# A change to a kernel

A Trainium2 kernel in raw Bass. Each change is traced through the code before it is run; then its result is given, and at the end why.

## The inputs

From the reference program:

~~~python
kernel_name = 'mk_macaron_d1_jaxref_r8_0da64a'
_drawn_inputs = setup_inputs
def setup_inputs(seed: int=0):
    np.random.seed(seed)
    _w = jnp.asarray
    def _L0_attn_setup():
        import jax, jax.numpy as jnp
        import numpy as np
        BATCH, SEQ, D_EMBED, N_HEADS, D_HEAD = (1, 256, 128, 16, 64)
        MASK_VAL = 10000000000.0
        key = jax.random.key(seed)
        ks = jax.random.split(key, 5)
        s = 1.0 / np.sqrt(D_EMBED).astype(np.float32)
        return {'x': jax.random.normal(ks[0], (BATCH, SEQ, D_EMBED), jnp.float32), 'W_Q': jax.random.normal(ks[1], (N_HEADS, D_HEAD, D_EMBED), jnp.float32) * s, 'W_K': jax.random.normal(ks[2], (N_HEADS, D_HEAD, D_EMBED), jnp.float32) * s, 'W_V': jax.random.normal(ks[3], (N_HEADS, D_HEAD, D_EMBED), jnp.float32) * s, 'W_O': jax.random.normal(ks[4], (N_HEADS, D_EMBED, D_HEAD), jnp.float32) * s}
    _L0_attn_in = _L0_attn_setup()
    def _L0_ffn_setup():
        import jax, jax.numpy as jnp
        import numpy as np
        NEG_INF = jnp.float32(-1000000000.0)
        def _router(x, Wr, br, top_k=2):
            logits = jnp.einsum('bsd,de->bse', x, Wr) + br
            _, top_idx = jax.lax.top_k(logits, top_k)
            num_experts = logits.shape[-1]
            mask = jnp.any(top_idx[..., None] == jnp.arange(num_experts), axis=-2)
            sparse_logits = jnp.where(mask, logits, NEG_INF)
            weights = jax.nn.softmax(sparse_logits, axis=-1)
            return (weights, top_idx, mask)
        key = jax.random.key(seed)
        ks = jax.random.split(key, 8)
        B, S, D, E, H = (4, 256, 128, 8, 512)
        sd = 1.0 / np.sqrt(D)
        sh = 1.0 / np.sqrt(H)
        x = jax.random.normal(ks[0], (B, S, D), dtype=jnp.float32)
        Wr = jax.random.normal(ks[1], (D, E), dtype=jnp.float32) * sd
        br = jnp.zeros((E,), dtype=jnp.float32)
        W1 = jax.random.normal(ks[2], (E, D, H), dtype=jnp.float32) * sd
        b1 = jnp.zeros((E, H), dtype=jnp.float32)
        W2 = jax.random.normal(ks[3], (E, H, D), dtype=jnp.float32) * sh
        b2 = jnp.zeros((E, D), dtype=jnp.float32)
        return {'x': x, 'Wr': Wr, 'br': br, 'W1': W1, 'b1': b1, 'W2': W2, 'b2': b2}
    _L0_ffn_in = _L0_ffn_setup()
    _d = {'L0_attn_x': _L0_attn_in['x'], 'L0_attn_W_Q': _L0_attn_in['W_Q'], 'L0_attn_W_K': _L0_attn_in['W_K'], 'L0_attn_W_V': _L0_attn_in['W_V'], 'L0_attn_W_O': _L0_attn_in['W_O'], 'L0_ffn_Wr': _L0_ffn_in['Wr'], 'L0_ffn_br': _L0_ffn_in['br'], 'L0_ffn_W1': _L0_ffn_in['W1'], 'L0_ffn_b1': _L0_ffn_in['b1'], 'L0_ffn_W2': _L0_ffn_in['W2'], 'L0_ffn_b2': _L0_ffn_in['b2']}
    _x0 = _d['L0_attn_x']
    _d['L0_attn_x'] = jax.random.normal(jax.random.fold_in(jax.random.key(seed), 1), (8, 512, 128), dtype=_x0.dtype)
    del _x0
    return _d
def setup_inputs(seed=0):
    import zlib
    import numpy as np
    out = dict(_drawn_inputs(seed))
    spreads = {'L0_ffn_br': (0.0, 0.1), 'L0_ffn_b1': (0.0, 0.1), 'L0_ffn_b2': (0.0, 0.1)}
    factors = {}
    for name, (base, spread) in spreads.items():
        noise = np.random.default_rng([zlib.crc32(name.encode()), seed]).standard_normal(out[name].shape)
        drawn = base * np.exp(spread * noise) if base else spread * noise
        out[name] = jnp.asarray(drawn.astype(out[name].dtype))
    for name, factor in factors.items():
        out[name] = (out[name] * factor).astype(out[name].dtype)
    return out
~~~

## The kernel

This version passes the check below. Parts that the changes do not touch are left out, as marked.

~~~python
import concourse.bass as bass
from concourse import mybir
from contextlib import ExitStack
def macaron_block_kernel(
    nc: bass.Bass,
    x: bass.AP,
    w_q: bass.AP,
    w_k: bass.AP,
    w_v: bass.AP,
    w_o: bass.AP,
    w_r: bass.AP,
    b_r: bass.AP,
# ... lines 13 to 17 left out
):
# ... lines 19 to 25 left out
    P = 128
    BATCH, SEQ, D = x.shape
# ... lines 28 to 33 left out
    EXPERTS, _, HIDDEN = w_1.shape
# ... lines 35 to 39 left out
    R = 2
    TS = R * P
    ROW = D + 16
    TOK, BEST, GATE1, STEP = range(D, D + 4)
    EARLY = 8
    NTS = [0, (TOP * TOKENS + EXPERTS * (TS - 1)) // TS]
    def full_tiles(batches):
        return -(-(TOP * batches * SEQ - EXPERTS * (TS - 1)) // TS)
    def whole_by(batches):
        return -(-(TOP * batches * SEQ - EARLY * P - EXPERTS * (TS - 1)) // TS)
    SEEN = range(3, 7)
    ORDERED = whole_by(SEEN[-1])
    UNITS_LEFT = (TOP * TOKENS - EARLY * P + EXPERTS * (P - 1)) // P
    LATE_HALVES = EXPERTS + 1 if (UNITS_LEFT - EXPERTS) % 2 else EXPERTS
    LAST_FULL = (UNITS_LEFT - LATE_HALVES) // 2 - ORDERED
    FIRST_NEEDED = EXPERTS - 2
    LAST_KINDS = [0] * FIRST_NEEDED + [1] * FIRST_NEEDED + [1] * (LATE_HALVES - FIRST_NEEDED) + [0] * (LAST_FULL - FIRST_NEEDED)
    HALVES = [1] * EARLY + [0] * ORDERED + LAST_KINDS
    NTS[0] = len(HALVES)
    FIRST = [0, NTS[0]]
    RESULTS = [sum(P if h else TS for h in HALVES[:n]) for n in range(NTS[0] + 1)]
    assert TOP * 2 * SEQ - EXPERTS * (P - 1) > (EARLY - 1) * P and whole_by(SEEN[0]) > 0
    LANDED = {0: 2, EARLY: SEEN[0], **{EARLY + whole_by(b - 1): b for b in SEEN[1:]}, EARLY + ORDERED: BATCH}
    def half(f, n):
        return f == 0 and HALVES[n] == 1
    def halved(c):
        return c < NTS[0] and HALVES[c] == 1
    def side(f, n):
        return (n + (1 - f) * (NTS[0] - 1)) % 2
    def ring_slot(c):
        return c % RING[0] if c < NTS[0] else (c - NTS[0]) % RING[1]
    def last_user(c):
        return max([b for b in range(c) if ring_slot(b) == ring_slot(c)], default=None)
    def landed(c):
        return 16 * sum(ring_slot(b) == ring_slot(c) for b in range(c + 1))
    def splits(c):
        return sum(not half(0, n) for n in range(min(c, NTS[0]))) + max(0, c - NTS[0])
    UNITS = [(0, range(0, 2)), (0, range(2, 5)), (0, range(5, BATCH)), *((1, range(b, b + 1)) for b in range(BATCH))]
    U1 = 3
    TABLES = [[(0, EARLY, range(0, 2)), (EARLY, EARLY + ORDERED, range(2, SEEN[-1])), (EARLY + ORDERED, NTS[0], range(SEEN[-1], BATCH))],
              [(0, full_tiles(6), range(0, 6)), (full_tiles(6), full_tiles(7), range(6, 7)), (full_tiles(7), NTS[1], range(7, BATCH))]]
    TURNS = [(), ()]
    FIRST_DONE = TABLES[0][2][0] + 2 * FIRST_NEEDED
    assert SEQ == 2 * TS and FIRST_DONE < NTS[0]
    def done_after(b):
# ... lines 85 to 97 stand in the diff
            return ctx.enter_context(nc.sbuf_tensor(name, shape, dt))
        def sem(name):
            return ctx.enter_context(nc.semaphore(name))
        ident = sb("ident", [P, P])
        causal = sb("causal", [P, SEQ])
        before_bf = sb("before_bf", [P, P], bf16)
        ones_bf = sb("ones_bf", [P, P], bf16)
        ones = sb("ones", [P, P])
        wq_hi, wk_hi, wv_hi = (sb(f"w{n}_hi", [D, PAIRS * P], fp32r) for n in "qkv")
        wq_lo, wk_lo, wv_lo = (sb(f"w{n}_lo", [D, PAIRS * P], fp32r) for n in "qkv")
        wo_t = sb("wo_t", [P, PAIRS * D])
        w2_sb = sb("w2_sb", [P, EXPERTS * CHUNKS * D])
        b1_t = sb("b1_t", [P, EXPERTS * CHUNKS])
        b2_bc = sb("b2_bc", [P, EXPERTS, D])
        wr_sb = sb("wr_sb", [D, EXPERTS])
        br_bc = sb("br_bc", [P, EXPERTS])
        xg = [sb(f"xg{i}", [P, R * ROW])[:, :] for i in range(RING[1])]
        w1_raw = [sb(f"w1_raw{i}", [D, HIDDEN])[:, :] for i in range(RING[1])]
        xr1 = [sb(f"xr1_{i}", [P, QT, ROW])[:, :, :] for i in range(2)]
        xh = [sb(f"xh{i}", [D, P]) for i in range(2)]
        y_sb = [sb(f"y_sb{i}", [P, R, D]) for i in range(YRING)]
        class Lots:
            def __init__(self, name, columns):
                self.columns, self.used = columns, 0
                self.t = sb(name, [P, columns])
            def __call__(self, columns):
                self.used += columns
                assert self.used <= self.columns
                return self.t[:, self.used - columns:self.used]
        xs = sb("xs", [P, TILES, D])
        lot = Lots("arena", 11776)
        xr0 = lot(TILES * ROW).rearrange("p (t d) -> p t d", t=TILES)
        b2g = [[lot(R * D).rearrange("p (r d) -> p r d", r=R) for i in range(4)]]
        lot.used = 0
        b2g.append([lot(R * D).rearrange("p (r d) -> p r d", r=R) for i in range(4)])
        lot.used = 0
        P_COL = [0, P, 3 * P, 6 * P]
        PT_COL = [0, 4 * P, 7 * P, 9 * P]
        probs = [[lot(10 * P) for h in range(2)] for i in range(2)]
        probs_t = lot(20 * P)
        v_sb = [lot(QT * 4 * P).rearrange("p (k m) -> p k m", k=QT) for i in range(2)]
        lot.used -= 2 * QT * 4 * P
        behind_h_t = lot.used + 2 * CHUNKS * TS
        h_t = [lot(CHUNKS * TS).rearrange("p (k m) -> p k m", k=CHUNKS) for i in range(2)]
        free = [*range(4 * R * D, behind_h_t - 2 * CHUNKS * TS, SEQ), *range(behind_h_t, lot.columns - SEQ + 1, SEQ)]
# ... lines 143 to 265 left out
        psum = ctx.enter_context(nc.psum_tensor("psum", [P, 8, 512], fp32))
        bank = [psum[:, i, :] for i in range(8)]
        x_loaded = [sem(f"x_loaded{u}") for u in range(U1)]
# ... lines 269 to 284 left out
        logits_ps = sem("logits_ps")
        logits_taken = sem("logits_taken")
# ... lines 287 to 295 left out
        there_ready = sem("there_ready")
# ... lines 297 to 299 left out
        order_ps = sem("order_ps")
        hits_ready = sem("hits_ready")
        facts_ps = sem("facts_ps")
        tabled = sem("tabled")
# ... lines 304 to 365 left out
        def starts_table(f, n):
            return n in [n0 for n0, _, _ in TABLES[f]]
        def table_of(f, n):
            return [n0 <= n < n1 for n0, n1, _ in TABLES[f]].index(True)
        def tables(f, t):
            return f * len(TABLES[0]) + t + 1
# ... lines 372 to 380 left out
        def first_unit(g):
            return [g in batches for _, batches in UNITS[:U1]].index(True)
        def rows_of(u):
            f, batches = UNITS[u]
            return xr1[batches[0] % 2] if f else xr0[:, unit_tiles(u), :]
# ... lines 386 to 391 left out
        XT_BANK, AUX = bank[2], bank[3]
# ... lines 393 to 396 left out
        RANKS0, FACTS0 = AUX[:, 0:64], AUX[:, 64:64 + 2 * LAST]
# ... lines 398 to 408 left out
        def route_step(b):
            return 5 if b + 1 < BATCH else 4
        def counted(i):
            b, s = divmod(i, PAIRS)
            if s == 0 and b >= 2:
                return b - 2
            return BATCH - 2 if i == STEPS - 2 else None
        TURN_STEP, PUT_STEP, JOIN_STEP = 4, 4, 5
        KEY_STEP, ORDER_STEP, LIST_STEP = 2, 3, 5
        def prob_tile(i, h, t):
            return probs[i % 2][h][:, P_COL[t]:P_COL[t] + (t + 1) * P]
        block = ctx.enter_context(nc.Block())
        @block.sync
        def _(sp):
            def blank_rows(f, row):
                rows = x_slots[f][bass.ds(row, TS), :].rearrange("(p r) d -> p (r d)", r=R)
                return sp.dma_start(rows, blank[:, :])
            x_tiles = x_rows.rearrange("(t p) d -> p t d", p=P)
            for u in range(U1):
                sp.dma_start(xs[:, unit_tiles(u), :], x_tiles[:, unit_tiles(u), :]).then_inc(x_loaded[u], 16)
            sp.dma_start(wq_nat, w_q.rearrange("(j a) h e -> (a h) j e", a=2)).then_inc(w_loaded, 16)
            sp.dma_start(wk_nat, w_k.rearrange("(j a) h e -> (a h) j e", a=2)).then_inc(w_loaded, 16)
            sp.dma_start(wv_nat, w_v.rearrange("(j a) h e -> (a h) j e", a=2)).then_inc(w_loaded, 16)
            sp.dma_start(wo_nat, w_o.rearrange("a e h -> e a h")).then_inc(w_loaded, 16)
            sp.dma_start(b2_bc[:, :, :], b_2.rearrange("(o e) d -> o e d", o=1).broadcast_to([P, EXPERTS, D])).then_inc(w2_loaded, 16)
            sp.dma_start(w2_sb[:, :].rearrange("p (e d) -> p e d", d=D), w_2.rearrange("e (c p) d -> p (e c) d", p=P)).then_inc(w2_loaded, 16)
            sp.wait_ge(zeros_ready, 1)
            for f in range(2):
                blank_rows(f, SPARE).then_inc(blanked[f], 16)
            def blank_ends(f, first, experts):
                _, values = nc.values_load_multi_w_load_instructions(
                    end_i[f][0:1, first:first + experts], engines=[mybir.EngineType.SP], min_val=0, max_val=SPARE - TS,
                    skip_runtime_bounds_check_because="an expert's rows end a tile before its region's end at the latest")
                for row in values:
                    blank_rows(f, row).then_inc(blanked[f], 16)
            known = {}
            def know(f, n):
                if starts_table(f, n):
                    sp.wait_ge(tabled, tables(f, table_of(f, n)))
                known[f, n] = number_of(mybir.EngineType.SP, row_i[f], n, SPARE), expert(mybir.EngineType.SP, f, n)
            def load_tile(f, n):
                c = FIRST[f] + n
                if (f, n) not in known:
                    know(f, n)
# ... lines 453 to 458 stand in the diff
                    sp.wait_ge(bias_ps, 1)
                elif before is not None and halved(before):
                    sp.wait_ge(up_ps, 2 * (before + 1))
                elif before is not None:
                    sp.wait_ge(w1_lo_ready, splits(before + 1))
                sp.dma_start(w1_raw[ring_slot(c)], w_1[bass.ds(e, 1), :, :].rearrange("o d n -> (o d) n")).then_inc(w1_loaded[ring_slot(c)], 16)
# ... lines 465 to 472 stand in the diff
                            sp.wait_ge(x_put[b], SCATTERED)
                if f == 0 and n in LANDED:
                    puts = TOP * QT * LANDED[n]
                    for j in range(UNDERWAY):
                        sp.wait_ge(x_lane[j], 16 * len(range(j, puts, UNDERWAY)))
                if before is not None:
                    sp.wait_ge(row_taken, before + 1)
                if half(f, n):
                    sp.dma_start(xg[ring_slot(c)][:, 0:ROW], x_slots[f][bass.ds(row, P), :]).then_inc(xg_loaded[ring_slot(c)], 16)
                else:
                    sp.dma_start(xg[ring_slot(c)], x_slots[f][bass.ds(row, TS), :].rearrange("(p r) d -> p (r d)", r=R)).then_inc(xg_loaded[ring_slot(c)], 16)
                if n + 1 < NTS[f] and not starts_table(f, n + 1):
                    know(f, n + 1)
            def store_tile(n):
                sp.wait_ge(y_ready, n + 1)
                r = 1 if half(0, n) else R
                sp.dma_start(y_tiles[RESULTS[n]:RESULTS[n + 1], :].rearrange("(p r) d -> p r d", r=r), y_sb[n % YRING][:, 0:r, :]).then_inc(y_stored[n % YRING], 16)
            def spread_sums(i):
                par = i % 2
                sp.wait_ge(inv_ready, i + 1)
                sp.dma_start(inv_dram[par].rearrange("h q t -> q h t"), inv_sum[par][:, :, :]).then_inc(inv_stored, 16)
                sp.wait_ge(inv_stored, 16 * (i + 1))
                for h in range(2):
                    sp.dma_start(
                        inv_bc[par][h * DH:(h + 1) * DH, :, :],
                        inv_dram[par, h].rearrange("q (o t) -> o q t", o=1).broadcast_to([DH, P, QT]),
                    ).then_inc(inv_loaded[par], 16)
            for n in range(NTS[0]):
                load_tile(0, n)
                if n >= BEHIND:
                    store_tile(n - BEHIND)
            for n in range(NTS[0] - BEHIND, NTS[0]):
                store_tile(n)
            for k in range(TOP):
                sp.dma_start(batch_rows(y_rows, k * BATCH + BATCH - 1),
                             causal[:, 0:P].rearrange("p (o d) -> p o d", o=1).broadcast_to([P, QT, D])).then_inc(rows_zeroed, 16)
            for i in range(STEPS):
                spread_sums(i)
                if STEPS - 4 <= i < STEPS - 4 + RING[1]:
                    load_tile(1, i - (STEPS - 4))
            def fetch_results(b):
                if b == 0 or done_after(b) > done_after(b - 1):
                    for j in range(YRING):
                        sp.wait_ge(y_put[j], R * stored(last_in_place(j, min(done_after(b), DIRECT))))
                for k in range(TOP):
                    sp.dma_start(ye[b][k], batch_rows(y_rows, k * BATCH + b)).then_inc(ye_loaded[b], 16)
# ... lines 519 to 524 left out
            sp.wait_ge(out_stored, 16 * BATCH)
        @block.gpsimd
        def _(pool):
# ... lines 528 to 580 left out
            def put(u, k, t, done):
                f = UNITS[u][0]
                at_tile = unit_tiles(u).start + t
                pool.indirect_dma_start(
                    out=x_slots[f][:, :], out_offset=bass.IndirectOffsetOnAxis(ap=slot[f][:, k, at_tile:at_tile + 1], axis=0),
                    in_=rows_of(u)[:, t, :], in_offset=None).then_inc(done, 16)
# ... lines 587 to 635 left out
            for u in range(U1):
# ... lines 637 to 657 left out
            for i in range(STEPS):
# ... lines 659 to 672 left out
                if b >= 2 and first <= s < first + QT:
                    pool.wait_ge(routed, U1 + b - 1)
                    for k in range(TOP):
                        put(U1 + b - 2, k, s - first, x_put[b - 2])
            pool.wait_ge(routed, U1 + 7)
            for j in range(TOP * QT):
# ... lines 679 to 684 left out
                put(U1 + 6, j % TOP, j // TOP, x_put[6])
            pool.wait_ge(rows_zeroed, 16 * TOP)
            for n in range(DIRECT):
                put_results(n)
                if n == LAST_PUT_AT + 6:
# ... lines 690 to 692 left out
                if n == LAST_PUT_AT:
                    pool.wait_ge(routed, U1 + 8)
                for j in range(TOP * QT):
                    if n == LAST_PUT_AT + max(j // 2, j - 3):
                        put(U1 + 7, j % TOP, j // TOP, x_put[7])
        @block.scalar
        def _(act):
# ... lines 700 to 734 left out
                act.activation(w1_hi[side(f, n)][:, :], w1_raw[ring_slot(c)], ACT.Copy).then_inc(w1_hi_ready, 1)
            def high_x(f, n):
                c = FIRST[f] + n
                act.wait_ge(xgt_ps, c + 1)
                wait(act, up_ps, 2 * (c - 1))
                if half(f, n):
                    act.activation(xh[side(f, n)][:, :], XT_BANK[:, 0:P], ACT.Copy).then_inc(xg_hi_ready, 1)
                else:
                    act.activation(xg_hi[side(f, n)][:, :], XT_BANK[:, 0:TS], ACT.Copy).then_inc(xg_hi_ready, 1)
            known = {}
            def relu(f, n):
                c = FIRST[f] + n
                rows = P if half(f, n) else TS
                if starts_table(f, n):
                    act.wait_ge(tabled, tables(f, table_of(f, n)))
                e = expert(mybir.EngineType.Activation, f, n)
                known[n] = e
                wait(act, y_ps, c - 1)
                for k in range(CHUNKS):
                    if k % 2 == 0:
                        act.wait_ge(up_ps, 2 * c + k // 2 + 1)
                    ins = act.activation(h_t[side(f, n)][:, k, 0:rows], H_BANKS[side(f, n)][k // 2][:, k % 2 * rows:(k % 2 + 1) * rows], ACT.Relu,
                                         bias=b1_t[:, bass.ds(e * CHUNKS + k, 1)])
                    if k % 2 == 1:
                        ins.then_inc(h_ready, 1)
            def weigh_bias(n):
                act.wait_ge(row_taken, FIRST[1] + n + 1)
                act.wait_ge(y_ready, FIRST[1] + n - 3)
                for r in range(R):
                    ins = act.activation(b2g[1][n % 4][:, r, :], b2_bc[:, bass.ds(known[n], 1), :].rearrange("p o d -> p (o d)"), ACT.Copy,
                                         scale=gate[n % 4][:, r:r + 1])
                ins.then_inc(b2_ready, 1)
            width_of_last = len(UNITS[U1 - 1][1]) * QT
            def experts(f):
                for n in range(f, NTS[f]):
                    turning = n + 1 in TURNS[f]
                    if not turning and n + 1 < NTS[f]:
                        high_x(f, n + 1)
                    relu(f, n)
                    if f == 1:
                        weigh_bias(n)
                    if f == 0 and n < width_of_last:
                        normalise_tile(TILES - width_of_last + n)
                    if turning:
                        high_w(f, n + 1)
# ... lines 780 to 788 stand in the diff
            def take_q(i):
                act.wait_ge(qk_ps, 2 * i + 2)
                wait(act, s_ps, S_USES * (i - 1))
                act.activation(q_hi[i % 2][:, :], Q_BANK, ACT.Copy).then_inc(q_hi_ready, 1)
            def take_k(i):
                act.wait_ge(qk_ps, 2 * i + 1)
                act.activation(k_hi[i % 2][:, :], K_BANK, ACT.Copy).then_inc(k_hi_ready, 1)
            def take_v(c, ring):
                act.wait_ge(v_ps, c + 1)
                wait(act, z_ps, V_PAIRS * (c // QT - 1))
                act.activation(v_sb[c // QT % 2][:, c % QT, :], ring, ACT.Copy).then_inc(v_ready, 1)
            def exps(i, use, tiles):
                act.wait_ge(max_ready, S_USES * i + use + 1)
                for t in tiles:
                    for h in range(2):
                        ins = act.activation(prob_tile(i, h, t), prob_tile(i, h, t), ACT.Exp, scale=-1.0,
                                             bias=neg_max[i % 2][:, h, t:t + 1], accum_out=row_sum[i % 2][:, h, t:t + 1])
                ins.then_inc(exp_done, 1)
            def transposed(i):
                wait(act, z_ps, i)
                for g in (0, 2, 3):
                    act.wait_ge(pt_ps, PT_USES * i + g + 1)
                    act.activation(four_turned(g), turned_bank(i, g), ACT.Copy).then_inc(pt_act, 1)
            def attention():
                take_k(0)
                take_q(0)
                for c in range(QT - 1):
                    take_v(c, (RING_A, RING_B)[c % 2])
                for i in range(STEPS):
                    b, s = divmod(i, PAIRS)
                    if i == STEPS - 1:
                        act.wait_ge(s_ps, S_USES * (STEPS - 1))
                        high_w(1, 0)
                    if i > 0:
                        transposed(i - 1)
                    if i == STEPS - 1:
                        high_x(1, 0)
                    exps(i, 0, [3])
                    if i + 1 < STEPS:
                        take_k(i + 1)
                        take_q(i + 1)
                    exps(i, 1, [2])
                    if s == TURN_STEP and b + 1 < BATCH:
                        take_for_attention(b + 1, RING_A)
                    if s == route_step(b) and b > 0:
# ... lines 834 to 836 left out
                    if counted(i) is not None:
                        take_gates(U1 + counted(i))
# ... lines 839 to 876 left out
        def _(dve):
# ... lines 878 to 890 left out
            def finish(work):
                for _ in work:
                    pass
# ... lines 894 to 955 left out
            def take_logits(u, source):
# ... lines 957 to 959 left out
                if UNITS[u][0] == 0:
# ... lines 961 to 963 left out
                    dve.tensor_tensor(logit[:, 0:w, :], raw[:, 0:w, :], per_expert(br_bc[:, :], u), ALU.add).then_inc(logits_taken, 1)
                else:
                    dve.tensor_tensor(logit[:, 0:w, :], source[:, 0:w * EXPERTS].rearrange("p (t e) -> p t e", e=EXPERTS),
                                      per_expert(br_bc[:, :], u), ALU.add).then_inc(logits_taken, 1)
            def choose(u):
                w = width(u)
                rows = rows_of(u)
                dve.wait_ge(logits_taken, u + 1)
# ... lines 972 to 995 left out
            def weigh(u):
                w = width(u)
                rows = rows_of(u)
# ... lines 999 to 1011 left out
            def place_rows(u, source):
                f, batches = UNITS[u]
                w = width(u)
                rows = rows_of(u)
# ... lines 1016 to 1050 left out
            def seek_tiles(t):
                last = t == len(TABLES[1]) - 1
# ... lines 1053 to 1081 left out
            def order_tiles(t, source):
                n0, n1, _ = TABLES[1][t]
                w = n1 - n0
                dve.wait_ge(order_ps, t + 1)
                step = mark(dve.tensor_copy(chosen[:, :], source[:, 0:1]))
                yield
                after(step)
                for i in range(3):
                    ins = dve.tensor_scalar(hits[:, i, 0:w], tile_no[:, 0:w], chosen[:, 0:1], facts_there[:, i:i + 1],
                                            ALU.is_equal, ALU.mult)
                ins.then_inc(hits_ready, 1)
                yield
                if t + 1 < len(TABLES[1]):
                    step = mark(dve.scalar_tensor_tensor(out=chosen[:, :], in0=chosen[:, :], scalar=float(w), in1=there[:, :],
                                                         op0=ALU.is_lt, op1=ALU.mult))
                    yield
                    after(step)
                    step = mark(dve.tensor_tensor(todo[:, :], todo[:, :], chosen[:, :], ALU.subtract))
                    yield
                    after(step)
            def write_table(f, t, fact):
                n0, n1, _ = TABLES[f][t]
# ... lines 1104 to 1117 left out
                dve.tensor_scalar(e_i[f][:, cols], e_i[f][:, cols], float(EXPERTS - 1), None, ALU.min).then_inc(tabled, 1)
                yield
            def write_second(t, source):
                n0, n1, _ = TABLES[1][t]
                dve.wait_ge(facts_ps, t + 1)
                yield from write_table(1, t, [source[:, 8 + i * NTS[1]:8 + i * NTS[1] + n1 - n0] for i in range(3)])
            def write_first(t):
                n0, n1, _ = TABLES[0][t]
# ... lines 1126 to 1322 left out
            def take_row(f, n, work=()):
                c = FIRST[f] + n
                tall = 1 if half(f, n) else R
                if starts_table(f, n):
                    dve.wait_ge(tabled, tables(f, table_of(f, n)))
# ... lines 1328 to 1386 left out
                                                   scalar=gate[n % 4][:, r:r + 1], in1=b2g[f][n % 4][:, r, :],
                                                   op0=ALU.mult, op1=ALU.add)
                ins.then_inc(y_ready, 1)
            def split_for_attention(b):
                dve.wait_ge(xn_hi_ready, b + 1)
                dve.tensor_tensor(xn_lo[b % 2][:, :], RING_A, xn_hi[b % 2][:, :].bitcast(fp32),
                                  ALU.subtract).then_inc(xn_lo_ready, 1)
            def experts(f):
                if f == 0:
                    work = whole_tiles()
                    take_row(f, 0)
                else:
                    work = last_unit()
                for n in range(f, NTS[f]):
                    turning = n + 1 in TURNS[f]
                    pace = 3 if f == 0 and n <= WHOLE_AT else 1
                    combining = f == 1 and n >= COMBINE_AT
                    among = work if f == 1 and not combining or f == 0 and n > NORM_AT else ()
                    if not combining:
                        go_on(work, pace)
                    if n >= 2 and n not in TURNS[f]:
                        take_y(f, n - 2, among)
                    if combining and n == COMBINE_AT + 1 or f == 1 and n == NTS[1] - 1:
                        go_on(work)
                    if turning:
                        take_y(f, n - 1)
                    if not combining:
                        go_on(work, pace)
                    if f == 0 and n == WHOLE_AT:
                        finish(work)
                    if f == 0 and n == WHOLE_AT + 1:
                        finish(whole_ranks())
                    if f == 0 and n == WHOLE_AT + 3:
                        finish(write_first(1))
                        work = last_tiles()
                    if f == 0 and n == LAST_AT:
                        finish(work)
                    if f == 0 and n == LAST_AT + 1:
                        work = last_ranks()
                    if f == 0 and n == LAST_AT + 3:
                        finish(work)
                    if f == 0 and n == LAST_AT + 4:
                        finish(write_first(2))
                        work = find_all()
# ... lines 1431 to 1458 stand in the diff
                    if turning:
                        low_w(f, n + 1)
                    if n + 1 < NTS[f]:
                        low_x(f, n + 1)
                        among = work if f == 1 and not combining or f == 0 and n >= NORM_AT else ()
                        go_on(among)
                        take_row(f, n + 1, among)
                    if combining and n + 1 != DIRECT + 1:
                        go_on(work)
                    elif pace > 1:
                        go_on(work, pace)
                    go_on(among)
                    if f == 1 and n + 1 >= DIRECT and n + 1 < NTS[1]:
                        holding = hold(n + 1)
                        finish(holding)
                    if n + 2 < NTS[f] and n + 2 not in TURNS[f]:
                        low_w(f, n + 2)
                    go_on(among)
                take_y(f, NTS[f] - 2)
                if f == 0:
                    finish(work)
                    split_for_attention(0)
                else:
                    go_on(work, 2)
                take_y(f, NTS[f] - 1)
                if f == 1:
                    finish(work)
            def split_q(i):
                dve.wait_ge(q_hi_ready, i + 1)
                dve.tensor_tensor(q_lo[i % 2][:, :], Q_BANK, q_hi[i % 2][:, :].bitcast(fp32), ALU.subtract).then_inc(qk_lo_ready, 1)
            def split_k(i):
                dve.wait_ge(k_hi_ready, i + 1)
                dve.tensor_tensor(k_lo[i % 2][:, :], K_BANK, k_hi[i % 2][:, :].bitcast(fp32), ALU.subtract).then_inc(qk_lo_ready, 1)
            def maxima(i, use, tiles):
                dve.wait_ge(s_ps, S_USES * i + use + 1)
                wait(dve, exp_done, S_USES * (i - 1))
                wait(dve, pt_ps, PT_USES * (i - 1))
                for t in tiles:
                    for h in range(2):
                        ins = dve.tensor_tensor_reduce(out=prob_tile(i, h, t), in0=score_tile(t, h), in1=causal[:, SEQ - (t + 1) * P:SEQ],
                                                       scale=-1.0, scalar=-2.0 * MASKED, op0=ALU.add, op1=ALU.min,
                                                       accum_out=neg_max[i % 2][:, h, t:t + 1])
                ins.then_inc(max_ready, 1)
            def invert(i):
# ... lines 1503 to 1525 left out
            def combine(b):
                if b == BATCH - 1:
                    dve.wait_ge(direct_ps, 1)
                    link(dve.tensor_tensor(batch_of(b), batch_of(b), AUX.rearrange("p (t d) -> p t d", t=QT), ALU.add))
# ... lines 1530 to 1576 left out
            def attention():
# ... lines 1578 to 1580 left out
                for i in range(STEPS):
# ... lines 1582 to 1598 left out
                    if i == STEPS - 2:
                        finish(work)
# ... lines 1601 to 1607 left out
                    if s == 0 and b > 0:
                        work = next_measures(b)
                        if b >= 2:
                            work = chain_of(place_rows(U1 + b - 2, RING_A), work)
                    if b > 0 and s == route_step(b) + 1:
                        finish(work)
                        take_logits(U1 + b - 1, RING_A)
                        work = choose(U1 + b - 1)
                    if b == BATCH - 1 and s == KEY_STEP:
                        finish(compare_tiles(0, RING_A))
                    if b == BATCH - 1 and s == ORDER_STEP:
                        finish(order_tiles(0, RING_A))
                    if b == BATCH - 1 and s == LIST_STEP:
                        finish(write_second(0, RING_A[:, P:]))
# ... lines 1622 to 1624 left out
                    if i == STEPS - 2:
                        work = place_rows(U1 + BATCH - 2, RING_A)
# ... lines 1627 to 1629 left out
                    if s == route_step(b) + 2 and b + 1 < BATCH:
                        finish(work)
                invert(STEPS - 1)
                transposed(STEPS - 1, 1)
                finish(work)
                transposed(STEPS - 1, 4)
                finish(seek_tiles(1))
# ... lines 1637 to 1640 left out
                finish(compare_tiles(1, AUX))
# ... lines 1642 to 1684 left out
            dve.scalar_tensor_tensor(out=wr_centred[:, :], in0=AUX[:, 3 * P:3 * P + EXPERTS], scalar=-1.0 / D, in1=wr_sb[:, :],
                                     op0=ALU.mult, op1=ALU.add).then_inc(centred, 1)
            finish(unit_measures(0))
            finish(unit_moments(0, 0))
# ... lines 1689 to 1691 left out
            finish(place_unit(0))
# ... lines 1693 to 1695 left out
            finish(split_some(0, 3))
            take_logits(2, LOGIT_BANKS[2])
            finish(choose(2))
# ... lines 1699 to 1705 left out
        def _(pe):
            def transpose_rows(g, rows, dst):
                if g >= BATCH:
                    pe.wait_ge(xr_ready, g + 1)
                for t in range(QT):
                    ins = pe.transpose(dst[:, t * P:(t + 1) * P], rows[:, t, 0:D], ident[:, :])
                ins.then_inc(xrt_ps, 1)
            def logits(g, dst, col, weights=wr_sb):
                pe.wait_ge(xt_taken, g + 1)
                for t in range(QT):
                    to = col + t * EXPERTS
                    ins = pe.matmul(dst[:, to:to + EXPERTS], xt[g % 2][:, t * P:(t + 1) * P], weights[:, :], start=True, stop=True)
                ins.then_inc(logits_ps, 1)
# ... lines 1719 to 1722 left out
            def first_logits(g):
                logits(g, LOGIT_BANKS[first_unit(g)], g * QT * EXPERTS, wr_centred)
# ... lines 1725 to 1740 left out
            def order_tiles(t, dst):
                pe.wait_ge(there_ready, t + 1)
                pe.matmul(dst[:, 0:1], later_bf[:, :], ones_bf[:, 0:1], start=True, stop=True).then_inc(order_ps, 1)
# ... lines 1744 to 1761 left out
            def list_first(t):
                n0, n1, _ = TABLES[0][t]
# ... lines 1764 to 1829 left out
                                        start=(k == 0), stop=(k == CHUNKS - 1))
                ins.then_inc(y_ps, 1)
            def add_directly(n):
                pe.wait_ge(hold_ready, n - DIRECT + 1)
                pe.wait_ge(y_ready, FIRST[1] + n + 1)
                for r in range(R):
                    for t in range(QT):
                        ins = pe.matmul(AUX[:, t * D:(t + 1) * D], holds[n - DIRECT][r][:, t * P:(t + 1) * P], y_sb[n % YRING][:, r, :],
                                        start=(n == DIRECT and r == 0 and t == 0), stop=(n + 1 == NTS[1] and r + 1 == R), skip_group_check=True)
                if n + 1 == NTS[1]:
                    ins.then_inc(direct_ps, 1)
            known = {}
            def know(f, n):
                if starts_table(f, n):
                    pe.wait_ge(tabled, tables(f, table_of(f, n)))
                known[f, n] = expert(mybir.EngineType.PE, f, n)
            def turn_for_attention(b):
                pe.wait_ge(xa_ready, b + 1)
                for t in range(QT):
                    ins = pe.transpose(RING_A[:, t * P:(t + 1) * P], xa[b % 2][:, t, :], ident[:, :])
                ins.then_inc(xat_ps, 1)
            def experts(f):
                if f == 0:
                    transpose_x(f, 0)
                    know(f, 0)
                for n in range(f, NTS[f]):
                    turning = n + 1 in TURNS[f]
                    if not turning and n + 1 < NTS[f]:
                        transpose_x(f, n + 1)
                    up(f, n)
                    if f == 1 and n == 1:
                        project_out(STEPS - 1)
                    if f == 1 and n == 2:
                        pe.wait_ge(o_added, BATCH)
                    if n >= 1:
                        down(f, n - 1)
                    if turning:
                        transpose_x(f, n + 1)
                    if f == 0 and n == WHOLE_AT:
                        order_whole()
                    if f == 0 and n == WHOLE_AT + 2:
                        list_first(1)
                    if f == 0 and n == LAST_AT:
                        order_last()
                    if f == 0 and n == LAST_AT + 3:
# ... lines 1875 to 1897 stand in the diff
                down(f, NTS[f] - 1)
                if f == 1:
                    for n in range(DIRECT, NTS[1]):
                        add_directly(n)
            def project_k(i):
                b = i // PAIRS
                if i % PAIRS == 0:
                    pe.wait_ge(xn_lo_ready, b + 1)
                split_matmul(K_BANK, wk_hi[:, pair_cols(i)], wk_lo[:, pair_cols(i)], xn_hi[b % 2][:, :], xn_lo[b % 2][:, :]).then_inc(qk_ps, 1)
            def project_q(i):
                b = i // PAIRS
                split_matmul(Q_BANK, wq_hi[:, pair_cols(i)], wq_lo[:, pair_cols(i)], xn_hi[b % 2][:, :], xn_lo[b % 2][:, :]).then_inc(qk_ps, 1)
            def project_v(c, ring):
                first = c // V_PAIRS * V_PAIRS
                b = first // PAIRS
                if c % PAIRS == 0:
                    pe.wait_ge(xn_lo_ready, b + 1)
                rows = slice(c % QT * P, (c % QT + 1) * P)
                cols = slice(pair_cols(first).start, pair_cols(first).start + V_PAIRS * P)
                split_matmul(ring, xn_hi[b % 2][:, rows], xn_lo[b % 2][:, rows], wv_hi[:, cols], wv_lo[:, cols]).then_inc(v_ps, 1)
            def scores(i, t):
                tile = slice(t * P, (t + 1) * P)
                for n, (k, q) in enumerate(((k_lo, q_hi), (k_hi, q_lo), (k_hi, q_hi))):
                    k, q = k[i % 2], q[i % 2]
                    for h in range(2):
                        m = slice(h * DH, (h + 1) * DH)
                        ins = pe.matmul(score_tile(t, h), k[m, tile], q[m, 0:(t + 1) * P], start=(n == 0), stop=(n == 2))
                return ins
            def ring_a_taken(i):
                b, s = divmod(i, PAIRS)
                if s == TURN_STEP and b + 1 < BATCH:
                    pe.wait_ge(xn_lo_ready, b + 2)
                if b > 0 and s == route_step(b):
                    pe.wait_ge(xt_taken, BATCH + b)
                if b > 0 and s == route_step(b) + 1:
                    pe.wait_ge(logits_taken, U1 + b)
                if counted(i) is not None:
                    pe.wait_ge(places_taken, U1 + counted(i) + 1)
                if b == BATCH - 1 and s == KEY_STEP:
                    pe.wait_ge(there_ready, 1)
                if b == BATCH - 1 and s == ORDER_STEP:
                    pe.wait_ge(hits_ready, 1)
                if b == BATCH - 1 and s == LIST_STEP:
                    pe.wait_ge(tabled, tables(1, 0))
# ... lines 1942 to 1982 left out
            def attention():
# ... lines 1984 to 1989 left out
                for i in range(STEPS):
# ... lines 1991 to 2017 left out
                    if b > 0 and s == route_step(b):
                        transpose_rows(BATCH + b - 1, rows_of(U1 + b - 1), RING_A)
                    if b == BATCH - 1 and s == LIST_STEP:
                        list_tiles(0, RING_A[:, P:])
                    if b > 0 and s == route_step(b) + 1:
                        logits(BATCH + b - 1, RING_A, 0)
                    if counted(i) is not None:
                        count(U1 + counted(i), RING_A)
                    if b == BATCH - 1 and s == KEY_STEP:
                        spread_keys(0, RING_A)
                    if b == BATCH - 1 and s == ORDER_STEP:
                        order_tiles(0, RING_A)
# ... lines 2030 to 2037 left out
                spread_keys(1, AUX)
# ... lines 2039 to 2046 left out
            pe.matmul(AUX[:, 3 * P:3 * P + EXPERTS], ones[:, :], wr_sb[:, :], start=True, stop=True).then_inc(centre_ps, 1)
# ... lines 2048 to 2077 left out
            pe.wait_ge(logits_taken, U1)
            pe.wait_ge(router_w_loaded, 32)
            prepare_bias()
            pe.wait_ge(places_taken, U1)
# ... lines 2082 to 2108 left out
~~~

## The check

Each version is built for the chip and then run in the instruction-level simulator with its race detector on. The run must end, and the outputs must be finite and agree with the reference within bounds. A version can fail by a data race, a semaphore race, a deadlock, NaN or inf, wrong values, a read of memory that it has not written, or a refusal by the build. The simulator fills memory that was never written with NaN and refuses most reads of bytes that still belong to an earlier tile.

## Change 1, to the kernel above

~~~diff
--- before.py
+++ after.py
@@ -85,13 +85,14 @@
         return max(TABLES[1][-1][0] + EXPERTS, (TOP * (b + 1) * SEQ + EXPERTS * (TS - 1)) // TS)
     DIRECT = NTS[1] - 2
     assert done_after(BATCH - 2) <= DIRECT
+    BLANK_BEHIND = {TABLES[1][-1][0] - 2: (0, 4), TABLES[1][-1][0] - 1: (4, 4)}
     RING, YRING = [5, 3], 12
     BEHIND = 5
     UNDERWAY = 8
     BLANK_AT = EARLY + 4
     WHOLE_AT, LAST_AT, NORM_AT = 1, 9, NTS[0] - 6
     FETCH_AT, COMBINE_AT = 34, 34
-    LAST_PUT_AT = 9
+    LAST_PUT_AT = 10
     ctx = ExitStack()
     with ctx:
         def sb(name, shape, dt=fp32):
@@ -453,6 +454,9 @@
                 row, e = known[f, n]
                 if f == 0 and 0 <= n - BLANK_AT < EXPERTS:
                     blank_ends(0, n - BLANK_AT, 1)
+                if f == 1 and n in BLANK_BEHIND:
+                    sp.wait_ge(tabled, tables(1, len(TABLES[1]) - 1))
+                    blank_ends(1, *BLANK_BEHIND[n])
                 before = last_user(c)
                 if before is None and c >= RING[1]:
                     sp.wait_ge(wt_ps, 8)
@@ -465,8 +469,6 @@
                 if starts_table(f, n):
                     t = table_of(f, n)
                     if t == len(TABLES[f]) - 1:
-                        if f == 1:
-                            blank_ends(1, 0, EXPERTS)
                         sp.wait_ge(blanked[f], 16 * (EXPERTS + 1))
                     if f == 1:
                         for b in TABLES[f][t][2]:
@@ -780,9 +782,9 @@
                         high_x(f, n + 1)
                     if n + 2 < NTS[f] and n + 2 not in TURNS[f]:
                         high_w(f, n + 2)
-                    if f == 1 and n == 4:
+                    if f == 1 and n == 5:
                         take_rows(15, AUX)
-                    if f == 1 and n == 8:
+                    if f == 1 and n == 10:
                         take_gates(U1 + 7)
                 if f == 0:
                     take_for_attention(0, RING_A)
@@ -1431,28 +1433,28 @@
                     if f == 0 and n == NORM_AT:
                         finish(work)
                         work = first_norm()
-                    if f == 1 and n == 2:
-                        finish(order_tiles(1, AUX[:, P:]))
-                    if f == 1 and n == 3:
-                        finish(write_second(1, AUX[:, 2 * P:]))
+                    if f == 1 and n == 4:
                         finish(work)
-                    if f == 1 and n == 6:
+                    if f == 1 and n == 7:
                         take_logits(U1 + 7, AUX)
                         work = choose(U1 + 7)
                     if f == 1 and n == 8:
+                        finish(order_tiles(1, AUX[:, P:]))
+                    if f == 1 and n == 10:
+                        finish(write_second(1, AUX[:, 2 * P:]))
                         finish(work)
-                    if f == 1 and n == 9:
+                    if f == 1 and n == 11:
                         work = place_rows(U1 + 7, AUX)
-                    if f == 1 and n == 10:
+                    if f == 1 and n == 12:
                         finish(work)
                         work = seek_tiles(2)
-                    if f == 1 and n == 11:
+                    if f == 1 and n == 13:
                         finish(work)
-                    if f == 1 and n == 12:
+                    if f == 1 and n == 14:
                         finish(compare_tiles(2, AUX))
-                    if f == 1 and n == 13:
+                    if f == 1 and n == 15:
                         finish(order_tiles(2, AUX[:, P:]))
-                    if f == 1 and n == 14:
+                    if f == 1 and n == 16:
                         finish(write_second(2, AUX[:, 2 * P:]))
                     if f == 1 and n == COMBINE_AT:
                         work = combine_all()
@@ -1875,23 +1877,21 @@
                         list_first(2)
                     if n + 1 < NTS[f]:
                         know(f, n + 1)
-                    if f == 1 and n == 1:
+                    if f == 1 and n == 5:
+                        transpose_rows(15, rows_of(U1 + 7), AUX)
+                    if f == 1 and n == 6:
+                        logits(15, AUX, 0)
                         order_tiles(1, AUX[:, P:])
-                    if f == 1 and n == 2:
+                    if f == 1 and n == 9:
                         list_tiles(1, AUX[:, 2 * P:])
-                    if f == 1 and n == 4:
-                        pe.wait_ge(tabled, tables(1, 1))
-                        transpose_rows(15, rows_of(U1 + 7), AUX)
-                    if f == 1 and n == 5:
-                        logits(15, AUX, 0)
-                    if f == 1 and n == 8:
+                    if f == 1 and n == 10:
                         pe.wait_ge(logits_taken, U1 + 8)
                         count(U1 + 7, AUX)
-                    if f == 1 and n == 11:
+                    if f == 1 and n == 13:
                         spread_keys(2, AUX)
-                    if f == 1 and n == 12:
+                    if f == 1 and n == 14:
                         order_tiles(2, AUX[:, P:])
-                    if f == 1 and n == 13:
+                    if f == 1 and n == 15:
                         list_tiles(2, AUX[:, 2 * P:])
                 if f == 0:
                     turn_for_attention(0)
~~~

### Trace

1. The diff, hunk by hunk.
 - Constants: adds `BLANK_BEHIND`, and `LAST_PUT_AT` goes from 9 to 10.
 - Sync, `load_tile`: `blank_ends(1, ...)` moves from the first tile of the last table to two earlier tiles, four experts each, behind a wait on `tabled`.
 - Scalar: `take_rows(15, AUX)` moves from n=4 to 5, `take_gates(U1 + 7)` from 8 to 10.
 - Vector: `order_tiles(1)` 2 to 8, `write_second(1)` 3 to 10, `finish(work)` 3 to 4, `take_logits(U1 + 7)` 6 to 7, `place_rows` 9 to 11, and the table 2 chain two later.
 - Tensor: `transpose_rows` 4 to 5, losing its wait on `tabled`; `logits` 5 to 6; `order_tiles(1)` 1 to 6, behind `logits`; `list_tiles(1)` 2 to 9; `count` 8 to 10; the table 2 chain two later. All of these use `AUX = bank[3]`.

2. Constants. TOP*TOKENS = 8192, so NTS[1] = (8192 + 2040)//256 = 39 and DIRECT = 37. `full_tiles(6)` = ceil(4104/256) = 17, and `full_tiles(7)` = ceil(5128/256) = 21. TABLES[1] is (0,17), (17,21), (21,39). `BLANK_BEHIND` is {19: (0,4), 20: (4,4)}. `tables(1, t)` is 4, 5, 6.

3. Can Sync stall for ever at tile 19 on `tabled` >= 6? The sixth count comes from `write_second(2)` on Vector at n=16. By then Vector has run `take_row(1, 16)` and `low_w(1, 17)`; Tensor's `list_tiles(2)` at n=15 needs tile 16 transposed, and `low_w(1, 18)` comes after the table. Tiles up to 18 were issued before Sync waits. Tile 17 needs count 5, from Vector n=10, whose inputs are tiles of table 0. No cycle there.

4. Blanking. The eight expert DMAs still give 8 increments plus the one for SPARE, so `sp.wait_ge(blanked[f], 16 * (EXPERTS + 1))` = 144 at tile 21 can be met. `end_i[1]` is read behind `tabled` >= 6, the same table as before. Tiles 19 and 20 lie in the table whose tiles are full by batch 7, while the blanks start at experts' ends. Closed on the printed lines.

5. Scatter of batch 7. Pool waits `routed` >= U1 + 8 after `put_results(10)`. The puts fall at n = 10, 10, 11, 11, 12, 12, 13, 14. `place_rows(U1 + 7)` starts on Vector at n=11 and finishes at n=12. Y slots: YRING = 12, so tile 22 is the first to reuse slot 10. Tile 21 needs `x_put[7]`, whose last put follows `put_results(14)`; result 14 is made at Vector n=16. No cycle.

6. Transposition at n=5 without the wait on `tabled`. It writes AUX 0:512. `pe.wait_ge(xr_ready, 16)` holds it; Vector's earlier AUX read, `compare_tiles(1, AUX)`, comes before the loop. Table 1's order column is no longer produced before it, so nothing is overwritten. Scalar reads at n=5 and `logits` waits `xt_taken` >= 16. This handoff closes.

7. Tensor n=6. The sequence is `transpose_x(1, 7)`, `up(1, 6)`, `down(1, 5)`, `know(1, 7)`, then
 - `logits(15, AUX, 0)`: AUX 0:32, `logits_ps` incremented on its last matmul;
 - `order_tiles(1, AUX[:, P:])`: waits `there_ready` >= 2, long met by `compare_tiles(1, AUX)`, and writes AUX column 128, incrementing `order_ps`.
 Vector reads AUX 0:32 in `take_logits(U1 + 7, AUX)` at n=7. Is that read ordered after the column-128 matmul? Vector waits for `order_ps` >= 2 only in `order_tiles(1)` at n=8, after the read. The lines 957 to 959 are left out; the natural count is `logits_ps`.

8. Could another wait on Vector imply it? Before the n=7 block Vector needs tile 7's transposition (Tensor n=6, before `up`), `w1_hi` of tile 8 (at the latest behind tile 6's `up`, also earlier), and `take_y(1, 5)`, whose `down(1, 5)` is issued at Tensor n=6 before `logits`. All of them precede `order_tiles`. In the other direction, `order_tiles` on Tensor waits only for `there_ready`, not for `logits_taken`. So the matmul into bank 3 and Vector's read of bank 3 have no order.

9. Are disjoint columns enough? The Trainium skill's PSUM page states that a TensorE write and a VectorE access to one bank and quadrant at once raise PSUM_COLLISION even at disjoint columns, and that guarding must go by bank and quadrant. Both accesses cover 128 partitions of bank 3. Columns 0:32 against 128 do not save it.

10. Comparison with the attention step that also shares a bank, b=7, s=5. Tensor issues `list_tiles(0, RING_A[:, P:])` first and `logits(14, RING_A, 0)` second; Vector reads the logits first, so waiting for the later matmul covers both writes. `ring_a_taken` then waits for both `logits_taken` and `tabled`. The new pair at n=6 is issued in the opposite order, and that cover is lost.

11. Tensor n=9 and 10. `list_tiles(1)` writes from column 264; its operand `hits` comes from Vector n=8, after `take_logits`, so that write is held if it waits for `hits_ready`. At n=10 Tensor waits `logits_taken` >= U1 + 8 (Vector n=7) and `count` writes AUX. Vector's `write_second(1, AUX[:, 2 * P:])` reads bank 3 at its own n=10. The old code had `pe.wait_ge(tabled, tables(1, 1))` before the next AUX write; it went with this move. The printed waits give no replacement: `up(1, 10)` needs work of Vector's iterations 8 and 9, and `choose` may finish through earlier `go_on` calls. Any wait inside `count` is left out, so this is a second likely conflict, less certain than step 7.

12. Table 2 chain. `spread_keys(2)` 13, `compare_tiles(2)` 14; order 14 and 15; list 15 and 16. Each Tensor item is one ahead of its Vector partner, as before. `take_gates` at 10 and `place_rows` at 11 match `count` at 10. The relative distances agree.

13. Weighing. Deadlock and blanking close on the counts. The `AUX` handoff does not: first met is the `order_tiles(1)` matmul into bank 3 against Vector's `take_logits` read, then `count` against `write_second(1)`. Values would likely stay right, since the columns seem disjoint, so the expected failure is a PSUM bank conflict reported as a data race. The doubt is the unseen waits and whether the accesses are reported when they only might overlap.

Verdict before the run: it fails with a data race (chance of passing: 32 in 100).

### Result

The version failed with a data race.

~~~text
PsumBankConflict: PSUM bank conflict (core 0): DVE READ(psum) and the earlier PE WRITE(psum) both use PSUM bank 3, partitions 0-31, and nothing orders them: the earlier instruction is PE instruction #5413 and engine DVE is only synchronized with PE instructions through #5412.
Prior Instruction I-22570 :  PE Matmult wait:S[there_ready]>=2 out=[dt.float32@psum_set+1664:[[4096, 128], [1, 1]]] in=[dt.bfloat16@ones_bf_set:[[128, 128], [1, 1]], dt.bfloat16@later_bf_set:[[128, 128], [1, 128]]] start_tensor_calc=True stop_tensor_calc=True tile_size=(128, 128) tile_position=(0, 0)  update:S[order_ps]++1
Current Instruction I-13653 : DVE TensorTensor wait:S[logits_ps]>=16 out=[dt.float32@logit_set:[[96, 128], [1, 32]]] in=[dt.float32@psum_set+1536:[[4096, 128], [1, 32]], dt.float32@br_bc_set:[[8, 128], [0, 4], [1, 8]]] op=AluOpType.add  update:S[logits_taken]++1
~~~

## Trying a fix

Steps 7 and 8 found it: PE's `order_ps` matmul (+1664, column 128) is issued after the `logits_ps` matmul #5412, so DVE's read at +1536 does not cover it. `order_tiles` must go first, behind `xt_taken`. Step 11 names the same slip at `count`.

~~~diff
--- before.py
+++ after.py
@@ -1881,10 +1881,12 @@
                         transpose_rows(15, rows_of(U1 + 7), AUX)
                     if f == 1 and n == 6:
+                        pe.wait_ge(xt_taken, 16)
+                        order_tiles(1, AUX[:, P:])
                         logits(15, AUX, 0)
-                        order_tiles(1, AUX[:, P:])
                     if f == 1 and n == 9:
                         list_tiles(1, AUX[:, 2 * P:])
                     if f == 1 and n == 10:
                         pe.wait_ge(logits_taken, U1 + 8)
+                        pe.wait_ge(tabled, tables(1, 1))
                         count(U1 + 7, AUX)
                     if f == 1 and n == 13:
~~~

The logits count now follows both writes, and `xt_taken` >= 16 protects the transposed rows from the earlier column write. The count of 5 on `tabled` comes from Vector at n=10, which needs Tensor only through n=9, so no cycle shows. The risk is in left-out lines: `choose` now runs around `order_tiles(1)` and may share scratch tiles with it, and `list_tiles` likely, not certainly, waits for `hits_ready`. Chance of passing: 76 in 100.

The patched version passed the check.

The run confirms that the swapped pair and the two added waits pass together; it was not run on a chip, and the `tabled` wait was not tested alone. The patch cures the named fault by order. The try says that `order_tiles` "must go first"; that is one cure, and a wait of Vector for `order_ps` >= 2 before its read would order the pair too (not run). It also calls step 11 "the same slip", but there a wait was removed, so that a write is not held behind a read. `xt_taken` >= 16 adds no lasting stall, since `logits` waits for the same count. What it gives up is that Tensor may no longer issue `count(U1 + 7, AUX)` at n=10 before Vector's `write_second(1)`. That `list_tiles` waits for `hits_ready` stays a guess at left-out lines.

## Why change 1 failed

The deciding rule comes from the message and from the Trainium skill's PSUM page: order accesses by bank and quadrant, disjoint columns included. Before the change, `order_tiles(1, ...)` stood at n=1 and `list_tiles(1, ...)` at n=2, and `pe.wait_ge(tabled, tables(1, 1))` at n=4 held the transposition, and so the logits behind it. If the accesses overlap on a chip, the page gives `PSUM_COLLISION`, status 1004, and mostly wrong reads; not run.

The trace in hindsight. The verdict before the run was right, by the right cause. Steps 7 and 8 decided it, naming the same write and read as the message; step 9 supplied the bank rule. Step 13 does not hold for a chip where it says "Values would likely stay right, since the columns seem disjoint": the PSUM page says colliding reads mostly return wrong data even at disjoint columns. Recounted and correct: 39 tiles, tables starting at 0, 17 and 21, `blanked` 144, puts at 10, 10, 11, 11, 12, 12, 13, 14. The second fault of step 11, `count` against `write_second(1)`, stays likely: no run showed it, and the patched version has the `tabled` wait there. Steps 7, 8 and 11 rested partly on left-out waits; the message settles those of 7 and 8 only. Step 10 already held the cure: issue the logits last, so that their count covers both writes.

To carry over. When work that shares a PSUM bank is re-timed, check each access against those that another engine makes to that bank, by bank and quadrant, and find the wait that orders the two: a wait on one matmul does not cover the next one in the queue. List the waits removed along with the old order too.
